# A change to a kernel

A Trainium2 kernel in Tile for eight cores. Each change is traced through the code before it is run; then its result is given, and at the end why.

## The kernel

This version passes the check below. Lines that stand in the diff are not repeated here, as marked.

~~~python
import numpy as np
import ml_dtypes
import concourse.bass as bass
import concourse.tile as tile
from concourse import mybir
from concourse.masks import make_identity
BF = mybir.dt.bfloat16
F32 = mybir.dt.float32
ALU = mybir.AluOpType
ACTF = mybir.ActivationFunctionType
AX = mybir.AxisListType
ENG = mybir.EngineType
P = 128
NR = 8
MC = 5
# ... lines 16 to 23 stand in the diff
    return {"x": (c8, None), "adj": (c8, None)}
def _select_table():
    t = np.zeros((8, 40, 10), np.float32)
    for c in range(8):
        for m in range(5):
# ... lines 29 to 34 stand in the diff
    table = nc.inline_tensor(_select_table(), name="chunk_select")
# ... lines 36 to 47 stand in the diff
        nc.scalar.dma_start(out=d40[0:16, :], in_=ins["L0_gnn_diag_u"][:].rearrange("(q p) -> q p", p=P))
        nc.scalar.dma_start(out=d40[16:40, :], in_=ins["L0_gnn_diag_i"][:].rearrange("(q p) -> q p", p=P))
        pid = nc.gpsimd.partition_id()
        sel = cst.tile([40, 10], BF, name="sel")
        nc.gpsimd.dma_start(out=sel[:], in_=table[bass.ds(pid, 1), :, :].rearrange("a q m -> (a q) m"))
        par = cst.tile([P, 4], BF, name="par")
        nc.gpsimd.dma_start(out=par[:, 0:2], in_=ins["L0_gnn_par_u"][:].partition_broadcast(P))
        nc.gpsimd.dma_start(out=par[:, 2:4], in_=ins["L0_gnn_par_i"][:].partition_broadcast(P))
        wui = cst.tile([P, F], BF, name="wui")
        nc.scalar.dma_start(out=wui[0:64, :], in_=ins["L0_gnn_W_u"][:, :])
        nc.scalar.dma_start(out=wui[64:128, :], in_=ins["L0_gnn_W_i"][:, :])
        anat = {}
        for p in range(NPAN):
            for m in range(MC):
# ... lines 62 to 100 stand in the diff
            wuic = cst.tile([P, F], BF, name="wuic")
# ... lines 102 to 356 stand in the diff
~~~

## The check

Each version is built for the chip and then run in the instruction-level simulator with its race detector on. The run must end, and the outputs must be finite and agree with the reference within bounds. A version can fail by a data race, a semaphore race, a deadlock, NaN or inf, wrong values, a read of memory that it has not written, or a refusal by the build. The simulator fills memory that was never written with NaN and refuses most reads of bytes that still belong to an earlier tile. Tile gives a tile its slot at its first write; tiles of one tag take their slots in the order in which the code first writes them, while other ready work may be reordered; a deadlock over slots is found when the kernel is built. The race detector takes semaphore waits and drains, with what follows from them, as order. Queue order serves between TensorE's matmuls and transposes, except in the row-tile case below; on another engine it does not order a compute instruction's write after an earlier compute instruction's read, whatever the distance. It also counts as data races, when nothing orders them, two engines on one PSUM bank and 32-partition quadrant, reads included; two matmuls from different row tiles of one tiling mode into one bank and quadrant; and two Pool instructions in which different Q7 cores both read or both write the same 16 partitions, the cores being counted from each operand's start partition. A wait on an engine's compute instruction covers its earlier compute instructions. Most reads of SBUF or PSUM bytes last written under another tensor's name are refused, padding included.

## Change 1, to the kernel above

~~~diff
--- before.py
+++ after.py
@@ -16,8 +16,6 @@
 F = 64
 NPAN = 5
 GROUPS = [list(range(8))]
-MA = [0, 1, 2]
-MB = [3, 4]
 LN_EPS = 1e-5
 def input_shard_spec():
     c8 = ("core_a", "core_b", "hbm")
@@ -29,6 +27,35 @@
             q = c * 5 + m
             t[c, q, m if q < 16 else 5 + m] = 1.0
     return t.astype(ml_dtypes.bfloat16)
+class PEOrder:
+    def __init__(self):
+        self.now = 0.0
+        self.tasks = []
+        self.done = {}
+    def add(self, key, prio, dur, ready, emit, after=None):
+        self.tasks.append((prio, len(self.tasks), key, dur, ready, emit, after))
+    def run(self):
+        pend = []
+        while pend or self.tasks:
+            pend = sorted(pend + self.tasks, key=lambda t: t[:2])
+            self.tasks = []
+            best, at = None, None
+            for t in pend:
+                r = t[4]()
+                if r is None:
+                    continue
+                if r <= self.now:
+                    best, at = t, self.now
+                    break
+                if at is None or r < at:
+                    best, at = t, r
+            assert best is not None
+            pend.remove(best)
+            best[5]()
+            self.now = at + best[3]
+            self.done[best[2]] = self.now
+            if best[6] is not None:
+                best[6]()
 def kernel(tc, ins, outs):
     nc = tc.nc
     x, adj, out = ins["x"], ins["adj"], outs[0]
@@ -36,12 +63,17 @@
     with (
         tc.sbuf_pool(name="big", bufs=1) as big,
         tc.sbuf_pool(name="const", bufs=1) as cst,
-        tc.sbuf_pool(name="work", bufs=2) as wk,
+        tc.sbuf_pool(name="work", bufs=3) as wk,
         tc.psum_pool(name="pacc", bufs=2) as pacc,
-        tc.psum_pool(name="ptr", bufs=3) as ptr,
-        tc.psum_pool(name="pz", bufs=1) as pz,
+        tc.psum_pool(name="ptr", bufs=4) as ptr,
+        tc.psum_pool(name="pz", bufs=2) as pz,
         tc.manual_schedule(engines={ENG.PE}),
     ):
+        ident = cst.tile([P, P], BF, name="ident")
+        make_identity(nc, ident[:])
+        warm = cst.tile([P, F], BF, name="warm")
+        nc.vector.memset(warm[:], 0.0)
+        nc.scalar.preload_act_table(ACTF.Sqrt)
         xb = cst.tile([P, MC, F], BF, name="xb")
         nc.sync.dma_start(out=xb[:], in_=x[:, :].rearrange("(m p) f -> p m f", p=P))
         d40 = cst.tile([40, P], BF, name="d40")
@@ -62,39 +94,43 @@
                 t = big.tile([P, 1024], BF, name=f"an{p}_{m}")
                 nc.sync.dma_start(out=t[:], in_=adj[m * P:(m + 1) * P, p * 1024:(p + 1) * 1024])
                 anat[p, m] = t
-        w2 = cst.tile([F, 2, F], BF, name="w2")
-        nc.gpsimd.dma_start(out=w2[:, 0, :], in_=ins["L2_gnn_W"][64:128, :])
-        nc.gpsimd.dma_start(out=w2[:, 1, :], in_=ins["L2_gnn_W"][0:64, :])
-        w3r = cst.tile([F, 4, F], BF, name="w3r")
-        nc.gpsimd.dma_start(out=w3r[:], in_=ins["L3_gnn_weight"][:, :, :].rearrange("k i o -> i k o"))
         vecs = cst.tile([P, 4, F], BF, name="vecs")
         for i, n in enumerate(("L0_gnn_ln_gamma", "L0_gnn_ln_beta", "L2_gnn_b", "L3_gnn_bias")):
-            nc.gpsimd.dma_start(out=vecs[:, i, :], in_=ins[n][:].partition_broadcast(P))
-        nc.scalar.preload_act_table(ACTF.Sqrt)
-        ident = cst.tile([P, P], BF, name="ident")
-        make_identity(nc, ident[:])
+            nc.sync.dma_start(out=vecs[:, i, :], in_=ins[n][:].partition_broadcast(P))
+        w2 = cst.tile([F, 2, F], BF, name="w2")
+        nc.sync.dma_start(out=w2[:, 0, :], in_=ins["L2_gnn_W"][64:128, :])
+        nc.sync.dma_start(out=w2[:, 1, :], in_=ins["L2_gnn_W"][0:64, :])
+        w3r = cst.tile([F, 4, F], BF, name="w3r")
+        nc.sync.dma_start(out=w3r[:], in_=ins["L3_gnn_weight"][:, :, :].rearrange("k i o -> i k o"))
         cen = cst.tile([F, F], BF, name="cen")
         nc.vector.tensor_scalar(cen[:], ident[0:64, 0:64], -1.0 / 64, None, ALU.add)
+        epsc = cst.tile([P, 1], F32, name="epsc")
+        nc.vector.memset(epsc[:], LN_EPS)
+        onec = cst.tile([P, 1], F32, name="onec")
+        nc.vector.memset(onec[:], 1.0)
         zg = []
         for p in range(NPAN):
             t = cst.tile([P, NR, 80], BF, name=f"zg{p}")
-            nc.gpsimd.memset(t[:, :, 64:65], 1.0)
+            nc.vector.memset(t[:, :, 64:65], 1.0)
             zg.append(t)
         zr = [cst.tile([P, NR, F], BF, name=f"zr{p}") for p in range(NPAN)]
-        ev = {}
-        for s in ("x1", "y", "b3", "b2", "b1", "o"):
-            ev[s] = (cst.tile([P, NR, 3, F], BF, name=f"evA_{s}"), cst.tile([P, NR, 2, F], BF, name=f"evB_{s}"))
-        shared = [t[:] for t in zg] + [t[:] for t in zr] + [t[:] for pr in ev.values() for t in pr]
-        with tc.collective(replica_groups=GROUPS, shared_outs=shared, sems=2 * NPAN + 12) as cc:
+        STAGES = ("x1", "y", "b3", "b2", "b1")
+        ev = {(s, m): cst.tile([P, NR, F], BF, name=f"ev_{s}{m}") for s in STAGES + ("o",) for m in range(MC)}
+        shared = [t[:] for t in zg] + [t[:] for t in zr] + [t[:] for t in ev.values()]
+        with tc.collective(replica_groups=GROUPS, shared_outs=shared, sems=2 * NPAN + 6 * MC) as cc:
             sems = list(cc.sems)
-            def gather(dst, src, pat):
+            def gather(dst, src):
                 s = sems.pop(0)
-                inc = cc.remote_dma_broadcast_einops(dst, src, remote_sem=s, repeat=pat)
+                inc = cc.remote_dma_broadcast_einops(dst, src, remote_sem=s, repeat="R p f -> S p R f")
                 cc.wait_inc(s, inc, acquire=[dst])
             def a2a(dst, src):
                 s = sems.pop(0)
                 inc = cc.remote_dma_broadcast_einops(dst, src, remote_sem=s, rearrange="R p S f -> S p R f")
                 cc.wait_inc(s, inc, acquire=[dst])
+            pe = PEOrder()
+            wps = ptr.tile([P, F], F32, name="wps", tag="tr")
+            for _ in range(36):
+                nc.tensor.matmul(wps[0:64, :], lhsT=warm[:], rhs=warm[:], start=True, stop=True)
             wm = wk.tile([P, 1], F32, name="wm")
             nc.vector.tensor_reduce(wm[:], wui[:], AX.X, ALU.add)
             nc.vector.tensor_scalar(wm[:], wm[:], 1.0 / 64, None, ALU.mult)
@@ -102,255 +138,294 @@
             nc.vector.tensor_scalar(wuic[:], wui[:], wm[:], None, ALU.subtract)
             pp = wk.tile([P, 2], F32, name="pp")
             nc.vector.tensor_tensor(pp[:], par[:, 0:4:2], par[:, 1:4:2], ALU.mult)
-            dps = ptr.tile([P, 10], F32, name="dps", tag="tr")
-            nc.tensor.matmul(dps[:], lhsT=d40[:], rhs=sel[:], start=True, stop=True)
-            dsc = wk.tile([P, 2, MC], F32, name="dsc")
-            nc.vector.tensor_scalar(dsc[:, 0, :], dps[:, 0:5], pp[:, 0:1], None, ALU.mult)
-            nc.vector.tensor_scalar(dsc[:, 1, :], dps[:, 5:10], pp[:, 1:2], None, ALU.mult)
-            xs = wk.tile([P, MC, 2, F], BF, name="xs")
-            for k in range(2):
-                nc.vector.tensor_tensor(xs[:, :, k, :], xb[:], dsc[:, k, :].unsqueeze(2).broadcast_to((P, MC, F)), ALU.mult)
-            def transposes(p, m):
-                tp = ptr.tile([P, 8, P], BF, name=f"tp{p}_{m}", tag="tr")
-                for b in range(8):
-                    nc.tensor.transpose(tp[:, b, :], anat[p, m][:, b * P:(b + 1) * P], ident[:])
-                return tp
+            xt = cst.tile([F, MC, P], BF, name="xt")
+            xs = cst.tile([P, MC, 2, F], BF, name="xs")
+            xst = cst.tile([P, MC, P], BF, name="xst")
+            e = cst.tile([P, MC, F], BF, name="e")
+            def emit_xt():
+                tp = pz.tile([F, MC, P], BF, name="xtp", tag="zt")
+                for m in range(MC):
+                    nc.tensor.transpose(tp[:, m, :], xb[:, m, :], ident[:])
+                nc.vector.tensor_copy(out=xt[:], in_=tp[:])
+            def emit_d():
+                dps = pz.tile([P, 10], F32, name="dps", tag="zt")
+                nc.tensor.matmul(dps[:], lhsT=d40[:], rhs=sel[:], start=True, stop=True)
+                dsc = wk.tile([P, 2, MC], F32, name="dsc")
+                for k in range(2):
+                    nc.vector.tensor_scalar(dsc[:, k, :], dps[:, 5 * k:5 * k + 5], pp[:, k:k + 1], None, ALU.mult)
+                    nc.vector.tensor_tensor(xs[:, :, k, :], xb[:], dsc[:, k, :].unsqueeze(2).broadcast_to((P, MC, F)), ALU.mult)
+            def emit_xst():
+                tp = pz.tile([P, MC, P], BF, name="xstp", tag="zt")
+                for m in range(MC):
+                    nc.tensor.transpose(tp[:, m, :], xs[:, m, :, :].rearrange("p a f -> p (a f)"), ident[:])
+                nc.vector.tensor_copy(out=xst[:], in_=tp[:])
+            def emit_e():
+                ep = pz.tile([P, MC, F], F32, name="ep", tag="zt")
+                for m in range(MC):
+                    nc.tensor.matmul(ep[:, m, :], lhsT=xt[:, m, :], rhs=cen[:], start=(m == 0), stop=False, skip_group_check=True)
+                for m in range(MC):
+                    nc.tensor.matmul(ep[:, m, :], lhsT=xst[:, m, :], rhs=wuic[:], start=False, stop=(m == MC - 1), skip_group_check=True)
+                nc.vector.tensor_copy(out=e[:], in_=ep[:])
+            def after(key, lat):
+                return lambda: None if key not in pe.done else pe.done[key] + lat
+            pe.now = 2.3
+            pe.add("xt", -5, 0.35, lambda: 2.6, emit_xt)
+            pe.add("d", -5, 0.05, lambda: 4.5, emit_d)
+            pe.add("xst", -5, 0.35, after("d", 0.9), emit_xst)
+            pe.add("e", -5, 0.35, after("xst", 0.6), emit_e)
             at = {}
-            def evac(p, m, tp, k):
-                t = big.tile([P, 8, P], BF, name=f"at{p}_{m}")
-                if k % 2:
-                    nc.vector.tensor_copy(out=t[:], in_=tp[:])
-                else:
-                    nc.scalar.copy(out=t[:], in_=tp[:])
-                at[p, m] = t
-            xtp = ptr.tile([F, MC, P], BF, name="xtp", tag="tr")
-            for m in range(MC):
-                nc.tensor.transpose(xtp[:, m, :], xb[:, m, :], ident[:])
-            xt = wk.tile([F, MC, P], BF, name="xt")
-            nc.scalar.copy(out=xt[:], in_=xtp[:])
-            xstp = ptr.tile([P, MC, P], BF, name="xstp", tag="tr")
-            for m in range(MC):
-                nc.tensor.transpose(xstp[:, m, :], xs[:, m, :, :].rearrange("p a f -> p (a f)"), ident[:])
-            xst = wk.tile([P, MC, P], BF, name="xst")
-            nc.vector.tensor_copy(out=xst[:], in_=xstp[:])
-            eps_ = ptr.tile([P, MC, F], F32, name="eps_", tag="tr")
-            for m in range(MC):
-                nc.tensor.matmul(eps_[:, m, :], lhsT=xt[:, m, :], rhs=cen[:], start=(m == 0), stop=False, skip_group_check=True)
-            for m in range(MC):
-                nc.tensor.matmul(eps_[:, m, :], lhsT=xst[:, m, :], rhs=wuic[:], start=False, stop=(m == MC - 1), skip_group_check=True)
-            e = cst.tile([P, MC, F], BF, name="e")
-            nc.scalar.copy(out=e[:], in_=eps_[:])
-            gam, bet, b2v, b3v = (vecs[:, i, :] for i in range(4))
-            xb2 = cst.tile([P, MC, F], F32, name="xb2")
-            nc.gpsimd.tensor_scalar(xb2[:], xb[:], 2.0, None, ALU.mult)
-            nc.gpsimd.tensor_tensor(xb2[:], xb2[:], bet.unsqueeze(1).broadcast_to((P, MC, F)), ALU.add)
-            w3 = cst.tile([F, 4, F], BF, name="w3")
-            nc.gpsimd.tensor_copy(out=w3[:, 0, :], in_=w3r[:, 3, :])
-            nc.gpsimd.tensor_copy(out=w3[:, 1, :], in_=w3r[:, 2, :])
-            nc.gpsimd.tensor_tensor(w3[:, 2, :], w3r[:, 1, :], w3r[:, 3, :], ALU.subtract)
-            nc.gpsimd.tensor_copy(out=w3[:, 3, :], in_=w3r[:, 0, :])
-            def zmm(p, m, zt):
-                for b in range(8):
-                    nc.tensor.matmul(zt[:, b, :], lhsT=anat[p, m][:, b * P:(b + 1) * P], rhs=e[:, m, :],
-                                     start=(m == 0 and b == 0), stop=(m == MC - 1 and b == 7), skip_group_check=True)
-            k = 0
-            for p in range(NPAN):
-                zt = pz.tile([P, NR, F], F32, name="zt")
-                for m in range(MC):
-                    tp = transposes(p, m)
-                    evac(p, m, tp, k)
-                    k += 1
-                    if p > 0:
-                        zmm(p, m, zt)
-                if p == 0:
-                    for m in range(MC):
-                        zmm(p, m, zt)
+            zts = {}
+            acc = {}
+            started = {}
+            def flags(s, n):
+                c = started.get(s, 0) + 1
+                started[s] = c
+                return c == 1, c == n
+            def emit_t(p, m):
+                def f():
+                    i = p * MC + m
+                    tp = ptr.tile([P, 8, P], BF, name=f"tp{p}_{m}", tag="tr")
+                    for b in range(8):
+                        nc.tensor.transpose(tp[:, b, :], anat[p, m][:, b * P:(b + 1) * P], ident[:])
+                    t = big.tile([P, 8, P], BF, name=f"at{p}_{m}")
+                    if i % 5 in (0, 2, 4):
+                        nc.vector.tensor_copy(out=t[:], in_=tp[:])
+                    else:
+                        nc.scalar.copy(out=t[:], in_=tp[:])
+                    at[p, m] = t
+                return f
+            def emit_z(p, m):
+                def f():
+                    if p not in zts:
+                        zts[p] = pz.tile([P, NR, F], F32, name=f"zt{p}", tag="zt")
+                    for b in range(8):
+                        st, sp = flags(("z", p), 40)
+                        nc.tensor.matmul(zts[p][:, b, :], lhsT=anat[p, m][:, b * P:(b + 1) * P], rhs=e[:, m, :],
+                                         start=st, stop=sp, skip_group_check=True)
+                return f
+            def z_done(p):
                 zp = wk.tile([P, NR, F], BF, name="zp")
-                nc.scalar.copy(out=zp[:], in_=zt[:])
+                nc.vector.tensor_copy(out=zp[:, 0:4, :], in_=zts[p][:, 0:4, :])
+                nc.scalar.copy(out=zp[:, 4:8, :], in_=zts[p][:, 4:8, :])
                 a2a(zr[p][:], zp[:])
                 zm = wk.tile([P, F], BF, name="zm")
                 with nc.allow_low_precision("bf16 exchange operand"):
                     nc.vector.tensor_reduce(zm[:], zr[p][:].rearrange("p r f -> p f r"), AX.X, ALU.add)
-                gather(zg[p][:, :, 0:64], zm[:], "R p f -> S p R f")
-            def block(kc, m):
-                return at[kc // 8, m][:, kc % 8, :]
-            def mms(acc, ms, kcs, rhs, first, last):
-                for i, kc in enumerate(kcs):
-                    for j, m in enumerate(ms):
-                        nc.tensor.matmul(acc[:, j, :], lhsT=block(kc, m), rhs=rhs(kc),
-                                         start=(first and i == 0 and j == 0),
-                                         stop=(last and i == len(kcs) - 1 and j == len(ms) - 1), skip_group_check=True)
-            accA = pacc.tile([P, 3, 65], F32, name="accA")
-            accB = pacc.tile([P, 2, 65], F32, name="accB")
-            for p in range(NPAN):
-                kcs = range(p * 8, p * 8 + 8)
-                mms(accA, MA, kcs, lambda kc: zg[kc // 8][:, kc % 8, 0:65], p == 0, p == NPAN - 1)
-                if p < NPAN - 1:
-                    mms(accB, MB, kcs, lambda kc: zg[kc // 8][:, kc % 8, 0:65], p == 0, False)
-            mms(accB, MB, range(32, 40), lambda kc: zg[kc // 8][:, kc % 8, 0:65], False, True)
-            def bc(ap, n):
-                return ap.unsqueeze(2).broadcast_to((P, n, F))
-            epsc = cst.tile([P, 1], F32, name="epsc")
-            nc.vector.memset(epsc[:], LN_EPS)
-            def rstd(dst, var):
-                nc.scalar.activation(dst, var, ACTF.Sqrt, bias=epsc[:])
-                nc.vector.reciprocal(dst, dst)
-            def layernorm(u, n, outf, outb):
-                st = wk.tile([P, n, 6], F32, name=f"st{n}")
-                mv = wk.tile([P, n, 2], F32, name=f"mv{n}")
-                for j in range(n):
-                    nc.vector.bn_stats(st[:, j, :], u[:, j, :])
-                for j in range(n):
-                    nc.vector.bn_aggr(mv[:, j, :], st[:, j, :])
-                rs = wk.tile([P, n], F32, name=f"rs{n}")
-                rstd(rs[:], mv[:, :, 1])
-                for j in range(n):
-                    nc.vector.tensor_scalar(outb[:, j, :], u[:, j, :], mv[:, j, 0:1], rs[:, j:j + 1], ALU.subtract, ALU.mult)
-                if outf is not None:
-                    for j in range(n):
-                        nc.gpsimd.tensor_scalar(outf[:, j, :], u[:, j, :], mv[:, j, 0:1], rs[:, j:j + 1], ALU.subtract, ALU.mult)
+                gather(zg[p][:, :, 0:64], zm[:])
+            acc["h"] = pacc.tile([P, MC, 65], F32, name="acc_h", tag="acc")
+            def emit_h(p, o):
+                def f():
+                    for b in range(8):
+                        st, sp = flags("h", 200)
+                        nc.tensor.matmul(acc["h"][:, o, :], lhsT=at[p, o][:, b, :], rhs=zg[p][:, b, 0:65],
+                                         start=st, stop=sp, skip_group_check=True)
+                return f
+            gam, bet, b2v, b3v = (vecs[:, i, :] for i in range(4))
+            xb2 = cst.tile([P, MC, F], F32, name="xb2")
+            w3 = cst.tile([F, 4, F], BF, name="w3")
+            cw3 = cst.tile([F, 4, F], BF, name="cw3")
+            def late_constants():
+                nc.vector.scalar_tensor_tensor(xb2[:], xb[:], 2.0, bet.unsqueeze(1).broadcast_to((P, MC, F)), ALU.mult, ALU.add)
+                nc.scalar.copy(out=w3[:, 0, :], in_=w3r[:, 3, :])
+                nc.scalar.copy(out=w3[:, 1, :], in_=w3r[:, 2, :])
+                nc.vector.tensor_tensor(w3[:, 2, :], w3r[:, 1, :], w3r[:, 3, :], ALU.subtract)
+                nc.scalar.copy(out=w3[:, 3, :], in_=w3r[:, 0, :])
+                cp = ptr.tile([F, 4, F], F32, name="cp", tag="tr")
+                nc.tensor.matmul(cp[:], lhsT=cen[:], rhs=w3[:], start=True, stop=True)
+                nc.scalar.copy(out=cw3[:], in_=cp[:])
             rdeg = cst.tile([P, MC], F32, name="rdeg")
-            x1 = cst.tile([P, MC, F], F32, name="x1")
+            x1 = cst.tile([P, MC, F], BF, name="x1")
             x1p = cst.tile([P, MC, F], F32, name="x1p")
             x2 = cst.tile([P, MC, F], F32, name="x2")
-            x3 = cst.tile([P, MC, F], F32, name="x3")
             xa = cst.tile([P, MC, F], F32, name="xa")
-            yb = cst.tile([P, MC, F], F32, name="yb")
-            xw = cst.tile([P, MC, 4, F], F32, name="xw")
+            u3 = cst.tile([P, MC, F], BF, name="u3")
+            mv3 = cst.tile([P, MC, 2], F32, name="mv3")
+            sd3 = cst.tile([P, MC], F32, name="sd3")
+            xw = cst.tile([P, MC, 3, F], F32, name="xw")
             fin = cst.tile([P, MC, F], F32, name="fin")
-            halves = ((0, MA), (1, MB))
-            def rank_gather(s, h, n, src):
-                gather(ev[s][h][:], src, "R p m f -> S p R m f")
-            def rhs_of(s):
-                def f(kc):
-                    r, m = divmod(kc, 5)
-                    return ev[s][0][:, r, m, :] if m < 3 else ev[s][1][:, r, m - 3, :]
-                return f
-            KA = [r * 5 + m for r in range(8) for m in MA]
-            KB = [r * 5 + m for r in range(8) for m in MB]
-            def stage(s, epilogue):
-                rhs = rhs_of(s)
-                a = pacc.tile([P, 3, F], F32, name=f"a_{s}", tag="accA")
-                b = pacc.tile([P, 2, F], F32, name=f"b_{s}", tag="accB")
-                mms(a, MA, KA, rhs, True, False)
-                mms(a, MA, KB, rhs, False, True)
-                mms(b, MB, KA, rhs, True, False)
-                mms(b, MB, KB, rhs, False, True)
-                epilogue(0, MA, a)
-                epilogue(1, MB, b)
-            def epi0(h, ms, ps):
-                n = len(ms)
-                lo, hi = ms[0], ms[-1] + 1
-                sq = wk.tile([P, n, F], F32, name=f"sq{n}")
-                nc.scalar.activation(sq[:], ps[:, :, 0:64], ACTF.Square, scale=0.125)
-                t = wk.tile([P, n, F], F32, name=f"t{n}")
-                nc.vector.tensor_tensor(t[:], ps[:, :, 0:64], gam.unsqueeze(1).broadcast_to((P, n, F)), ALU.mult)
-                var = wk.tile([P, n], F32, name=f"var{n}")
-                nc.vector.tensor_reduce(var[:], sq[:], AX.X, ALU.add)
-                rs = wk.tile([P, n], F32, name=f"rs0{n}")
-                rstd(rs[:], var[:])
-                u = wk.tile([P, n, F], F32, name=f"u{n}")
-                for j in range(n):
-                    nc.vector.scalar_tensor_tensor(u[:, j, :], t[:, j, :], rs[:, j:j + 1], xb2[:, lo + j, :], ALU.mult, ALU.add)
-                ob = wk.tile([P, n, F], BF, name=f"ob{n}")
-                layernorm(u, n, x1[:, lo:hi, :], ob)
-                rank_gather("x1", h, n, ob[:])
-                nc.vector.tensor_scalar(rdeg[:, lo:hi], ps[:, :, 64], 1.0, 1.0, ALU.add, ALU.max)
-                nc.vector.reciprocal(rdeg[:, lo:hi], rdeg[:, lo:hi])
-                nc.gpsimd.tensor_scalar(x1p[:, lo:hi, :], x1[:, lo:hi, :], 0.9, 1.0, ALU.mult, ALU.add)
-            epi0(0, MA, accA)
-            epi0(1, MB, accB)
-            def transposed(ob, n, tag):
-                tp = ptr.tile([F, n, P], BF, name=f"{tag}p{n}", tag="tr")
-                for j in range(n):
-                    nc.tensor.transpose(tp[:, j, :], ob[:, j, :], ident[:])
-                t = wk.tile([F, n, P], BF, name=f"{tag}t{n}")
-                nc.scalar.copy(out=t[:], in_=tp[:])
+            def stats(u, mv, sd):
+                st = wk.tile([P, 6], F32, name="st")
+                nc.vector.bn_stats(st[:], u)
+                nc.vector.bn_aggr(mv, st[:])
+                nc.scalar.activation(sd, mv[:, 1:2], ACTF.Sqrt, bias=epsc[:])
+                nc.vector.reciprocal(sd, sd)
+            def small(name, n=1):
+                t = wk.tile([P, n], F32, name=name)
                 return t
-            def epi1(h, ms, ps):
-                n = len(ms)
-                lo, hi = ms[0], ms[-1] + 1
-                pr = wk.tile([P, n, F], F32, name=f"pr{n}")
-                nc.vector.tensor_tensor(pr[:], x1[:, lo:hi, :], ps[:], ALU.mult)
-                o = wk.tile([P, n], F32, name=f"o{n}")
-                nc.vector.tensor_reduce(o[:], pr[:], AX.X, ALU.add)
-                nc.vector.tensor_scalar(o[:], o[:], 0.01, None, ALU.mult)
-                u = wk.tile([P, n, F], F32, name=f"u{n}")
-                nc.vector.tensor_tensor(u[:], x1p[:, lo:hi, :], bc(o[:], n), ALU.subtract)
-                ob = wk.tile([P, n, F], BF, name=f"ob{n}")
-                layernorm(u, n, x2[:, lo:hi, :], ob)
-                t = transposed(ob, n, "x2")
-                yp = ptr.tile([P, n, 2, F], F32, name=f"yp{n}", tag="tr")
-                for j in range(n):
-                    nc.tensor.matmul(yp[:, j, :, :], lhsT=t[:, j, :], rhs=w2[:], start=(j == 0), stop=(j == n - 1), skip_group_check=True)
-                yo = wk.tile([P, n, F], BF, name=f"yo{n}")
-                nc.vector.tensor_copy(out=yo[:], in_=yp[:, :, 0, :])
-                rank_gather("y", h, n, yo[:])
-                nc.scalar.copy(out=yb[:, lo:hi, :], in_=yp[:, :, 0, :])
-                nc.vector.tensor_tensor(xa[:, lo:hi, :], yp[:, :, 1, :], b2v.unsqueeze(1).broadcast_to((P, n, F)), ALU.add)
-            stage("x1", epi1)
-            def epi2(h, ms, ps):
-                n = len(ms)
-                lo, hi = ms[0], ms[-1] + 1
-                t0 = wk.tile([P, n, F], F32, name=f"t{n}")
-                nc.vector.tensor_tensor(t0[:], ps[:], yb[:, lo:hi, :], ALU.add)
-                zz = wk.tile([P, n, F], F32, name=f"zz{n}")
-                for j in range(n):
-                    nc.vector.scalar_tensor_tensor(zz[:, j, :], t0[:, j, :], rdeg[:, lo + j:lo + j + 1], xa[:, lo + j, :], ALU.mult, ALU.add)
-                r = wk.tile([P, n, F], F32, name=f"r{n}")
-                nc.vector.tensor_scalar(r[:], zz[:], 0.0, None, ALU.max)
-                sq = wk.tile([P, n, F], F32, name=f"sq{n}")
-                nc.scalar.activation(sq[:], r[:], ACTF.Square)
-                ss = wk.tile([P, n], F32, name=f"var{n}")
-                nc.vector.tensor_reduce(ss[:], sq[:], AX.X, ALU.add)
-                rs = wk.tile([P, n], F32, name=f"rs0{n}")
-                nc.scalar.activation(rs[:], ss[:], ACTF.Sqrt)
-                nc.vector.tensor_scalar(rs[:], rs[:], 1e-12, None, ALU.max)
-                nc.vector.reciprocal(rs[:], rs[:])
-                u = wk.tile([P, n, F], F32, name=f"u{n}")
-                for j in range(n):
-                    nc.vector.scalar_tensor_tensor(u[:, j, :], r[:, j, :], rs[:, j:j + 1], x2[:, lo + j, :], ALU.mult, ALU.add)
-                ob = wk.tile([P, n, F], BF, name=f"ob{n}")
-                layernorm(u, n, x3[:, lo:hi, :], ob)
-                t = transposed(ob, n, "x3")
-                bo = wk.tile([P, n, F], BF, name=f"yo{n}")
-                for j0 in range(0, n, 2):
-                    k2 = min(2, n - j0)
-                    xp = ptr.tile([P, k2, 4, F], F32, name=f"xp{k2}", tag="tr")
-                    for j in range(k2):
-                        nc.tensor.matmul(xp[:, j, :, :], lhsT=t[:, j0 + j, :], rhs=w3[:], start=(j == 0), stop=(j == k2 - 1), skip_group_check=True)
-                    nc.vector.tensor_copy(out=bo[:, j0:j0 + k2, :], in_=xp[:, :, 0, :])
-                    nc.scalar.copy(out=xw[:, lo + j0:lo + j0 + k2, :, :], in_=xp[:])
-                rank_gather("b3", h, n, bo[:])
-                g = nc.gpsimd
-                g.tensor_tensor(fin[:, lo:hi, :], xw[:, lo:hi, 3, :], x3[:, lo:hi, :], ALU.add)
-                g.tensor_tensor(fin[:, lo:hi, :], fin[:, lo:hi, :], b3v.unsqueeze(1).broadcast_to((P, n, F)), ALU.add)
-            stage("y", epi2)
-            def epi3(h, ms, ps):
-                n = len(ms)
-                lo, hi = ms[0], ms[-1] + 1
-                bo = wk.tile([P, n, F], BF, name=f"yo{n}")
-                nc.vector.scalar_tensor_tensor(bo[:], ps[:], 2.0, xw[:, lo:hi, 1, :], ALU.mult, ALU.add)
-                rank_gather("b2", h, n, bo[:])
-                nc.gpsimd.tensor_tensor(fin[:, lo:hi, :], fin[:, lo:hi, :], bo[:], ALU.subtract)
-            stage("b3", epi3)
-            def epi4(h, ms, ps):
-                n = len(ms)
-                lo, hi = ms[0], ms[-1] + 1
-                bo = wk.tile([P, n, F], BF, name=f"yo{n}")
-                nc.vector.scalar_tensor_tensor(bo[:], ps[:], 2.0, xw[:, lo:hi, 2, :], ALU.mult, ALU.add)
-                rank_gather("b1", h, n, bo[:])
-            stage("b2", epi4)
-            def epi5(h, ms, ps):
-                n = len(ms)
-                lo, hi = ms[0], ms[-1] + 1
-                u = wk.tile([P, n, F], F32, name=f"u{n}")
-                nc.vector.tensor_tensor(u[:], ps[:], fin[:, lo:hi, :], ALU.add)
-                ob = wk.tile([P, n, F], BF, name=f"ob{n}")
-                layernorm(u, n, None, ob)
-                rank_gather("o", h, n, ob[:])
+            def feat(name, dt=F32):
+                t = wk.tile([P, F], dt, name=name)
+                return t
+            def epi0(o):
+                ps = acc["h"][:, o, :]
+                sq, var, sd = feat("sq"), small("var"), small("sd")
+                nc.scalar.activation(sq[:], ps[:, 0:64], ACTF.Square, scale=0.125, accum_out=var[:])
+                t = feat("t")
+                nc.vector.tensor_tensor(t[:], ps[:, 0:64], gam, ALU.mult)
+                nc.scalar.activation(sd[:], var[:], ACTF.Sqrt, bias=epsc[:])
+                nc.vector.reciprocal(sd[:], sd[:])
+                u = feat("u")
+                nc.vector.scalar_tensor_tensor(u[:], t[:], sd[:], xb2[:, o, :], ALU.mult, ALU.add)
+                mv, sd1 = small("mv", 2), small("sd1")
+                stats(u[:], mv[:], sd1[:])
+                nc.vector.tensor_scalar(x1[:, o, :], u[:], mv[:, 0:1], sd1[:], ALU.subtract, ALU.mult)
+                gather(ev["x1", o][:], x1[:, o, :])
+                nc.scalar.activation(x1p[:, o, :], x1[:, o, :], ACTF.Identity, scale=0.9, bias=onec[:])
+                nc.vector.tensor_scalar(rdeg[:, o:o + 1], ps[:, 64:65], 1.0, 1.0, ALU.add, ALU.max)
+                nc.vector.reciprocal(rdeg[:, o:o + 1], rdeg[:, o:o + 1])
+            hold = {}
+            def transpose_to(key, src):
+                def f():
+                    tp = ptr.tile([F, P], BF, name="ep_t", tag="tr")
+                    nc.tensor.transpose(tp[:], src, ident[:])
+                    t = wk.tile([F, P], BF, name="ep_ts")
+                    nc.scalar.copy(out=t[:], in_=tp[:])
+                    hold[key] = t
+                return f
+            def epi1(o):
+                ps = acc["x1"][:, o, :]
+                j, os, u, us = feat("sq"), small("os"), feat("u"), small("us")
+                nc.vector.scalar_tensor_tensor(j[:], ps, -0.01, x1[:, o, :], ALU.mult, ALU.mult, accum_out=os[:])
+                nc.vector.tensor_scalar(u[:], x1p[:, o, :], os[:], 0.0, ALU.add, ALU.add, accum_out=us[:])
+                c = feat("c", BF)
+                nc.vector.scalar_tensor_tensor(c[:], us[:].broadcast_to((P, F)), -1.0 / 64, u[:], ALU.mult, ALU.add)
+                mv, sd = small("mv", 2), small("sd")
+                stats(u[:], mv[:], sd[:])
+                hold["c", o], hold["sd", o] = c, sd
+            def mm1(o):
+                yp = pz.tile([P, 2, F], F32, name="yp", tag="zt")
+                nc.tensor.matmul(yp[:], lhsT=hold["ct", o][:], rhs=w2[:], start=True, stop=True)
+                sd, c = hold["sd", o], hold["c", o]
+                yo = feat("yo", BF)
+                nc.vector.tensor_scalar(yo[:], yp[:, 0, :], sd[:], None, ALU.mult)
+                gather(ev["y", o][:], yo[:])
+                nc.vector.scalar_tensor_tensor(xa[:, o, :], yp[:, 1, :], sd[:], b2v, ALU.mult, ALU.add)
+                nc.vector.scalar_tensor_tensor(xa[:, o, :], yo[:], rdeg[:, o:o + 1], xa[:, o, :], ALU.mult, ALU.add)
+                nc.vector.tensor_scalar(x2[:, o, :], c[:], sd[:], None, ALU.mult)
+            def epi2(o):
+                ps = acc["y"][:, o, :]
+                zz, r, j, ss, nr = feat("zz"), feat("r"), feat("sq"), small("ss"), small("nr")
+                nc.vector.scalar_tensor_tensor(zz[:], ps, rdeg[:, o:o + 1], xa[:, o, :], ALU.mult, ALU.add)
+                nc.vector.scalar_tensor_tensor(j[:], zz[:], 0.0, zz[:], ALU.max, ALU.mult, accum_out=ss[:])
+                nc.scalar.activation(r[:], zz[:], ACTF.Relu)
+                nc.scalar.activation(nr[:], ss[:], ACTF.Sqrt)
+                nc.vector.tensor_scalar(nr[:], nr[:], 1e-12, None, ALU.max)
+                nc.vector.reciprocal(nr[:], nr[:])
+                nc.vector.scalar_tensor_tensor(u3[:, o, :], r[:], nr[:], x2[:, o, :], ALU.mult, ALU.add)
+                stats(u3[:, o, :], mv3[:, o, :], sd3[:, o:o + 1])
+            def mm2(o):
+                xp = pz.tile([P, 4, F], F32, name="xp", tag="zt")
+                nc.tensor.matmul(xp[:], lhsT=hold["ut", o][:], rhs=cw3[:], start=True, stop=True)
+                bo = feat("yo", BF)
+                nc.vector.tensor_scalar(bo[:], xp[:, 0, :], sd3[:, o:o + 1], None, ALU.mult)
+                gather(ev["b3", o][:], bo[:])
+                nc.vector.tensor_scalar(xw[:, o, :, :], xp[:, 1:4, :], sd3[:, o:o + 1], None, ALU.mult)
+            def epi3(o):
+                if o == 0:
+                    for m in range(MC):
+                        nc.vector.tensor_scalar(fin[:, m, :], u3[:, m, :], mv3[:, m, 0:1], sd3[:, m:m + 1], ALU.subtract, ALU.mult)
+                    nc.vector.tensor_tensor(fin[:], fin[:], xw[:, :, 2, :], ALU.add)
+                    nc.vector.tensor_tensor(fin[:], fin[:], b3v.unsqueeze(1).broadcast_to((P, MC, F)), ALU.add)
+                bo = feat("yo", BF)
+                nc.vector.scalar_tensor_tensor(bo[:], acc["b3"][:, o, :], 2.0, xw[:, o, 0, :], ALU.mult, ALU.add)
+                gather(ev["b2", o][:], bo[:])
+                nc.vector.tensor_tensor(fin[:, o, :], fin[:, o, :], bo[:], ALU.subtract)
+            def epi4(o):
+                bo = feat("yo", BF)
+                nc.vector.scalar_tensor_tensor(bo[:], acc["b2"][:, o, :], 2.0, xw[:, o, 1, :], ALU.mult, ALU.add)
+                gather(ev["b1", o][:], bo[:])
+            def epi5(o):
+                u, ob = feat("u"), feat("yo", BF)
+                nc.vector.tensor_tensor(u[:], acc["b1"][:, o, :], fin[:, o, :], ALU.add)
+                mv, sd = small("mv", 2), small("sd")
+                stats(u[:], mv[:], sd[:])
+                nc.vector.tensor_scalar(ob[:], u[:], mv[:, 0:1], sd[:], ALU.subtract, ALU.mult)
+                gather(ev["o", o][:], ob[:])
                 dst = out[:, :].rearrange("(r m p) f -> p r m f", p=P, m=MC)
-                for r in range(NR):
-                    q = nc.sync if r % 2 else nc.scalar
-                    q.dma_start(out=dst[:, r, lo:hi, :], in_=ev["o"][h][:, r, :, :])
-            stage("b1", epi5)
+                q = nc.sync if o % 2 else nc.scalar
+                q.dma_start(out=dst[:, :, o, :], in_=ev["o", o][:])
+            def arrive(p, m):
+                return 2.4 + 0.86 * (p * MC + m)
+            def ready_t(p, m):
+                i = p * MC + m
+                if i < 4:
+                    return lambda: arrive(p, m)
+                prev = ("T", *divmod(i - 4, MC))
+                return lambda: None if prev not in pe.done else max(arrive(p, m), pe.done[prev] + 1.0)
+            def ready_z(p, m):
+                return lambda: None if "e" not in pe.done else max(arrive(p, m), pe.done["e"] + 0.5)
+            zready = {}
+            kready = {}
+            server = {"t": 0.0}
+            def ready_h(p, o):
+                return lambda: max(zready[p], pe.done["T", p, o] + 0.9) if p in zready and ("T", p, o) in pe.done else None
+            def count(key, n, then):
+                left = [n]
+                def f():
+                    left[0] -= 1
+                    if left[0] == 0:
+                        then()
+                return f
+            def served(pace):
+                server["t"] = max(server["t"], pe.now) + pace
+                return server["t"] - pace
+            def zfin(p):
+                def f():
+                    zready[p] = pe.now + 3.4
+                    z_done(p)
+                return f
+            def h_end(o):
+                def f():
+                    epi0(o)
+                    kready["x1", o] = served(0.75) + 3.2
+                return f
+            zc = {p: count("z", MC, zfin(p)) for p in range(NPAN)}
+            hc = {o: count("h", NPAN, h_end(o)) for o in range(MC)}
+            for p in range(NPAN):
+                for m in range(MC):
+                    i = p * MC + m
+                    pe.add(("T", p, m), i + 0.5, 0.53, ready_t(p, m), emit_t(p, m))
+                    pe.add(("z", p, m), i, 0.265, ready_z(p, m), emit_z(p, m), zc[p])
+                    pe.add(("h", p, m), 100 + p * MC + m, 0.265, ready_h(p, m), emit_h(p, m), hc[m])
+            pe.add("late", 99, 0.07, lambda: 26.0, late_constants)
+            def unit(s, o, k):
+                def f():
+                    if s not in acc:
+                        acc[s] = pacc.tile([P, MC, F], F32, name=f"acc_{s}", tag="acc")
+                    for r in range(NR):
+                        st, sp = flags(s, 200)
+                        kc = r * MC + k
+                        nc.tensor.matmul(acc[s][:, o, :], lhsT=at[kc // 8, o][:, kc % 8, :], rhs=ev[s, k][:, r, :],
+                                         start=st, stop=sp, skip_group_check=True)
+                return f
+            def end_ln(s, nxt, o, epi, src, key, mm, prep, pace, prio):
+                def f():
+                    epi(o)
+                    tr = served(pace) + prep
+                    pe.add((key, o), prio - 50, 0.07, lambda: tr, transpose_to((key, o), src(o)))
+                    pe.add((key, "mm", o), prio - 50, 0.1, after((key, o), 0.5), lambda: mm(o), mm_end(nxt, o))
+                return f
+            def mm_end(nxt, o):
+                def f():
+                    kready[nxt, o] = pe.now + 1.45
+                return f
+            def end_cheb(nxt, o, epi):
+                def f():
+                    epi(o)
+                    if nxt is not None:
+                        kready[nxt, o] = served(0.25) + 1.5
+                return f
+            chain = {
+                "x1": lambda o, b: end_ln("x1", "y", o, epi1, lambda o: hold["c", o][:], "ct", mm1, 1.2, 1.0, b),
+                "y": lambda o, b: end_ln("y", "b3", o, epi2, lambda o: u3[:, o, :], "ut", mm2, 1.55, 1.0, b),
+                "b3": lambda o, b: end_cheb("b2", o, epi3),
+                "b2": lambda o, b: end_cheb("b1", o, epi4),
+                "b1": lambda o, b: end_cheb(None, o, epi5),
+            }
+            for i, s in enumerate(STAGES):
+                base = 200 * (i + 1)
+                for o in range(MC):
+                    c = count("u", MC, chain[s](o, base))
+                    for k in range(MC):
+                        prio = base + (k * 3 + o if o < 3 else 20 + 5 * o + k)
+                        pe.add((s, o, k), prio, 0.265, lambda s=s, k=k: kready.get((s, k)), unit(s, o, k), c)
+            pe.run()
~~~

### Trace

1. Hunks in order.
 - `MA`/`MB` dropped.
 - `PEOrder` added: a build-time list scheduler for PE emission.
 - Pools: `work` 2→3, `ptr` 3→4, `pz` 1→2. `ident` and the table preload move up; `warm` is added.
 - `vecs`, `w2`, `w3r` move from the gpsimd queue to sync; `epsc`, `onec` are early; the `zg` ones memset moves to VectorE.
 - `ev` becomes 30 tiles [128,8,64]; `sems=2*NPAN + 6*MC`.
 - Warm-up matmuls go into `wps`; the preamble becomes `emit_xt/d/xst/e` on tag `zt`.
 - T/z/h become tasks; `acc["h"]` is one bank, tag `acc`.
 - `late_constants`, per-chunk epilogues `epi0`..`epi5`, `mm1`, `mm2`, and per-chunk gathers and stages.

2. PSUM space. `tp` is 8*128*2 = 2048 B, one bank; `zt{p}` is 8*64*4 = 2048 B; `acc_h` is 5*65*4 = 1300 B; `xp` is 1024 B. Tags: `acc` 2 + `tr` 4 + `zt` 2 = 8 banks, exactly the eight available. SBUF: `ev` stays at 30 KiB, and `work` now holds rows of 256 B or so, apart from `zp`. No pressure arises.

3. Semaphores. Five `a2a`, five `zg` gathers and five each for x1, y, b3, b2, b1, o make 10 + 30 = 40 pops; `2*5 + 6*5` is 40. Each transfer has its own semaphore, so no wait can be met by another transfer's increment.

4. DMA queue move. Could `vecs`, `w2` or `w3r` need a cast, which the Trainium skill allows only on the gpsimd path? `wui` is BF and loads `L0_gnn_W_u` on `nc.scalar`; `x` and `adj` load into BF on `nc.sync`, so those inputs are already bf16. The dtypes of `L2_gnn_W` and the vectors are not printed; the same family of inputs suggests bf16. A small residue stays open.

5. Accumulation flags. `flags` gives start on count 1 only, stop on count n. z: 5 m × 8 = 40. h: 5×5×8 = 200. Each stage: 25 units × 8 = 200. One start per bank clears its bits; the first matmul of each other column range finds them clear and overwrites. So `h` for o=1 does not erase o=0. `ep` uses the same form: five K=64 matmuls, then five K=128 into the same columns, both starting at row 0.

6. Reading an open group. `epi0(0)` reads `acc["h"][:, 0, :]` while o=1..4 are still being accumulated in that bank. Does the PE write collide with the read? Tile orders any pair of different engines on one bank of a tensor, so the next `h` matmul waits for those reads. The values at o=0 are complete, since `hc[o]` counts NPAN=5 panels. The hardware allows a synchronised read in mid-group; `skip_group_check=True` is on each matmul.

7. `z_done` has VectorE read `zts[p][:, 0:4, :]` and ScalarE read `[:, 4:8, :]`, one bank. Unordered, this would be a bank conflict. The same bank tracking orders read against read; `epi0` likewise has Square on ScalarE and the `gam` product on VectorE over the same bank. Ordered.

8. PE order at the start. `now`=2.3. T(0,0) is ready at 2.4, `xt` at 2.6, `d` at 4.5; `xst` needs `d`, `e` needs `xst`, z needs `e`. `xt` has priority -5 and precedes `e`. Tag `zt`: xtp, dps, xstp, ep, zt0 alternate over two slots, each evacuated by VectorE from data PE already wrote.

9. Is `xb2` written in the trace before `epi0` reads it? `late` has priority 99, ready 26.0. z(4,4) cannot start before 2.4+0.86*24 = 23.04, so `zready[4]` is at least 23.04+0.265+3.4 = 26.7. No h(4,*) is ready before 26.7; at 26.0 or later `late` (99) beats 100 and up. So `xb2`, `w3` and `cw3` precede every `epi0` and `mm2`.

10. Slot cycle for held tiles. `c` and `sd` have 3 slots and live from `epi1(o)` to `mm1(o)`. Let o=0 end at T; o=1, 2 end at T+0.27, T+0.53. `ct` 0 is ready at T+1.2, issued at T+1.325 after three o=3 units, done T+1.395; its matmul is ready at T+1.895. It is issued at T+1.925, when the fifth o=3 unit has ended, so `mm1(0)` is traced after `epi1(3)`. Its `c(3)` needs the slot of `c(0)`, which `mm1(0)` reads in `x2`. Is that a cycle?

11. Only PE has a manual order. On PE, `mm1(0)` comes after units that need no more than the PSUM reads of earlier epilogues, and before `ct` 3. `mm1(0)` needs `ct` 0, slot `yp` and tile `yo`; none waits on `c(3)` or `sd(3)`. The release depends on all accessors, later-traced ones too, and VectorE's ready work may pass the blocked write. So `mm1(0)` runs, frees both slots, and `epi1(3)` continues. For o=4 the matmul of `ct` 1 is on PE by about T+2.9 while o=4 ends past T+3.2. No cycle.

12. Accumulator slots. `acc_x1` takes the second slot, `acc_y` that of `acc_h`, `acc_b3` that of `acc_x1`. A y unit needs `kready["y", k]`, hence `mm1(k)`, hence `epi1(k)`; remaining x1 units are ready with lower priority numbers. Every reader of the freed bank precedes the new writer.

13. Operand order across chunks. `epi3(0)` reads all of `u3`, `mv3`, `sd3`, `xw[:, :, 2, :]`. All five b3 units of o=0 are needed first, and each `kready["b3", k]` is set after `mm2(k)`. All written. Closures bind `o`, `s`, `k` by argument or default.

14. Algebra. `os` = -0.01·sum(ps·x1), u = x1p + os, as before. `c` = u - sum/64, so c·sd is the old x2. `yo` = (c·w2)·sd; `xa` = own·sd + b2 + yo·rdeg, then zz = ps·rdeg + xa, equal to (ps+yb)·rdeg + xa. `cw3` = cen·w3 (cen symmetric) centres u3 before the product. `xw` indices 0, 1, 2 replace 1, 2, 3. `kc = r*MC + k` matches `divmod(kc,5)`. Bf16 `x1`, `c` and `u3` add only bf16 rounding. The sum meaning of `accum_out` on `scalar_tensor_tensor` is something the Trainium skill does not say.

15. Operands. Each VectorE instruction has at most one PSUM tensor, every input starts at partition 0, and accumulators are F32. `wps` is never read. The `zg` memset covers column 64, the gather 0:64. The output DMA is [128,8,64] on both sides. GpSimd touches no PSUM.

16. Weighing. No certain fault appears. The riskiest access is `c(3)` over the slot that `mm1(0)` reads, closed by `mm1(0)` waiting on neither `c(3)` nor `sd(3)`; next is the mid-group read of `acc["h"]`, closed by bank ordering and `skip_group_check=True`. What stays open are input dtypes on the sync queue and accumulator semantics. The version is expected to pass.

Verdict before the run: it passes the check (chance of passing: 75 in 100).

### Result

The version passed the check.

## Why change 1 passed

A near version read memory that it had not written, or went out of bounds:

~~~text
concourse.bass_interp.WorkerFailure: Worker process crashed during simulation: 1 (exit code 1), 2 (exit code 1), 3 (exit code 1), 4 (exit code 1), 5 (exit code 1), 6 (exit code 1), 7 (exit code 1), 8 (exit code 1)
Worker 1 raised RuntimeError: Attempt to read data for sbuf tensor xb2_300 (id: 91) accessed memory that's uninitialized
(The other workers' errors are in this exception's `raised`, and on stderr.)
~~~

From that version to this one:

~~~diff
--- before.py
+++ after.py
@@ -387,5 +387,5 @@
                     pe.add(("z", p, m), i, 0.265, ready_z(p, m), emit_z(p, m), zc[p])
                     pe.add(("h", p, m), 100 + p * MC + m, 0.265, ready_h(p, m), emit_h(p, m), hc[m])
-            pe.add("late", 150, 0.07, lambda: 26.0, late_constants)
+            pe.add("late", 99, 0.07, lambda: 26.0, late_constants)
             def unit(s, o, k):
                 def f():
~~~

The order of emission decides it. Among the tasks that are ready, `PEOrder.run` calls the emitter with the lowest priority number first, and Tile takes dependencies from that traced order. A read of `xb2` traced before its write therefore has no write to wait for. `late_constants` writes `xb2`; `epi0(o)` reads `xb2[:, o, :]` once five `h` tasks of chunk o are out, the last of them `h(4, o)`.

The line that keeps it right is `pe.add("late", 99, 0.07, lambda: 26.0, late_constants)`. z(4,4) arrives at 2.4 + 0.86·24 = 23.04, so `zready[4]` is at least 23.04 + 0.265 + 3.4 = 26.705. No `h(4, o)` can be picked earlier, and from 26.0 on `late` at 99 beats every `h`, which hold 100 to 124. An idle PE would also take 26.0 before 26.705.

The near version differs only in 150. Now every ready `h` goes ahead of `late`. An idle PE would still have taken `late` at 26.0, so the failure shows that a backlog of `h` lasted past `zready[4]` and that `epi0` was emitted first. The message names `xb2_300`, read while "uninitialized", and `epi0` is the only reader of `xb2`. The rule comes from the code, from Tile's tracing of dependencies by access history, and from the message; the exact build-time schedule was not printed.

On a chip. No chip run of this version is shown, and a pass in the simulator leaves that open.

The trace in hindsight. The forecast was right. Step 9 decided it: it compared 99 with 100 and up, which is exactly what the near version breaks, and 26.0 with 26.7.

Step 8 is false in part: "each evacuated by VectorE" does not hold for zt0, whose columns 4:8 are read by `nc.scalar.copy(out=zp[:, 4:8, :], ...)`, as step 7 itself says.

Step 4 rested on a guess about input dtypes; the pass settles that the moved sync loads are accepted. The pass also settles, for this check, the sum meaning of `accum_out` left open in step 14, and the held `c` and `sd` slots of steps 10 and 11. Step 16 ranked `c(3)` as the riskiest access and did not mention `xb2`.

To carry over. Where a build-time priority list decides the order in which code is traced, check that each deferred constant's task outranks the tasks whose callbacks read it, and that its ready time comes before theirs.
